# A change to a kernel

A Trainium2 kernel in raw Bass. Each change is traced through the code before it is run; then its result is given, and at the end why.

## The inputs

From the reference program:

~~~python
kernel_name = 'mk_prb_d1_jaxref_r4_0c5936'
_drawn_inputs = setup_inputs
def setup_inputs(seed: int=0):
    np.random.seed(seed)
    _w = jnp.asarray
    def _L0_attn_setup():
        import jax, jax.numpy as jnp
        import numpy as np
        HIDDEN = 512
        KEY = 512
        EPS = 1e-05
        key = jax.random.key(seed)
        k1, k2, k3 = jax.random.split(key, 3)
        B, S = (4, 512)
        x = jax.random.normal(k1, (B, S, HIDDEN), dtype=jnp.float32)
        bq = 1.0 / np.sqrt(HIDDEN)
        qkv = jax.random.uniform(k2, (HIDDEN, KEY * 3), minval=-bq, maxval=bq, dtype=jnp.float32)
        bo = 1.0 / np.sqrt(KEY)
        o_proj = jax.random.uniform(k3, (KEY, HIDDEN), minval=-bo, maxval=bo, dtype=jnp.float32)
        gamma = jnp.ones((HIDDEN,), dtype=jnp.float32)
        beta = jnp.zeros((HIDDEN,), dtype=jnp.float32)
        return {'x': x, 'qkv': qkv, 'o_proj': o_proj, 'gamma': gamma, 'beta': beta}
    _L0_attn_in = _L0_attn_setup()
    def _L0_ffn_setup():
        import jax, jax.numpy as jnp
        import numpy as np
        def _sparsify_2to4(h):
            B, S, I = h.shape
            g = h.reshape(B, S, I // 4, 4)
            a = jnp.abs(g)
            _, idx = jax.lax.top_k(a, 2)
            pos = jnp.arange(4)
            mask = (pos == idx[..., 0:1]) | (pos == idx[..., 1:2])
            return (g * mask.astype(g.dtype)).reshape(B, S, I)
        key = jax.random.key(seed)
        k1, k2, k3, k4 = jax.random.split(key, 4)
        B, S, H, I = (4, 512, 512, 2048)
        x = jax.random.normal(k1, (B, S, H), dtype=jnp.float32)
        w_gate = jax.random.normal(k2, (H, I), dtype=jnp.float32) / np.sqrt(H)
        w_up = jax.random.normal(k3, (H, I), dtype=jnp.float32) / np.sqrt(H)
        w_down = jax.random.normal(k4, (I, H), dtype=jnp.float32) / np.sqrt(I)
        return {'x': x, 'w_gate': w_gate, 'w_up': w_up, 'w_down': w_down}
    _L0_ffn_in = _L0_ffn_setup()
    _d = {'L0_attn_x': _L0_attn_in['x'], 'L0_attn_qkv': _L0_attn_in['qkv'], 'L0_attn_o_proj': _L0_attn_in['o_proj'], 'L0_attn_gamma': _L0_attn_in['gamma'], 'L0_attn_beta': _L0_attn_in['beta'], 'L0_ffn_w_gate': _L0_ffn_in['w_gate'], 'L0_ffn_w_up': _L0_ffn_in['w_up'], 'L0_ffn_w_down': _L0_ffn_in['w_down']}
    _x0 = _d['L0_attn_x']
    _d['L0_attn_x'] = jax.random.normal(jax.random.fold_in(jax.random.key(seed), 1), (1, 2048, 512), dtype=_x0.dtype)
    del _x0
    return _d
def setup_inputs(seed=0):
    import zlib
    import numpy as np
    out = dict(_drawn_inputs(seed))
    spreads = {'L0_attn_gamma': (1.0, 0.6), 'L0_attn_beta': (0.0, 0.526)}
    factors = {'L0_attn_qkv': 3.124, 'L0_attn_o_proj': 2.993}
    for name, (base, spread) in spreads.items():
        noise = np.random.default_rng([zlib.crc32(name.encode()), seed]).standard_normal(out[name].shape)
        drawn = base * np.exp(spread * noise) if base else spread * noise
        out[name] = jnp.asarray(drawn.astype(out[name].dtype))
    for name, factor in factors.items():
        out[name] = (out[name] * factor).astype(out[name].dtype)
    return out
~~~

## The kernel

This version passes the check below. Parts that the changes do not touch are left out, as marked.

~~~python
import concourse.bass as bass
from concourse import mybir
from contextlib import ExitStack
ALU = mybir.AluOpType
ACT = mybir.ActivationFunctionType
AX = mybir.AxisListType
F32 = mybir.dt.float32
F32R = mybir.dt.float32r
BF16 = mybir.dt.bfloat16
P = 128
W = 512
EPS = 1e-5
# ... lines 13 to 15 left out
NOP = 7
def attention_ffn(nc, x, x_t, qkv_t, o_proj, gamma, beta, w_units, w_down, out):
    _, S, D = x.shape
    KT = D // P
    NT = S // P
    NCH = S // W
    TC = W // P
    G = 4
    NJ = w_down.shape[0] // (G * P)
# ... lines 25 to 28 left out
    xt_chunks = x_t.rearrange("(k p) (c w) -> c p k w", p=P, w=W)
# ... lines 30 to 36 left out
    NQ = 2 * NJ
    NWU = NQ * 4
    NDU = NJ * 2
    NU = NWU + NDU
    wop_dram = nc.dram_tensor("w_operands", (NWU, P, 2 * NOP * P), F32, kind="Internal").ap()
    dwop_dram = nc.dram_tensor("down_operands", (NJ, 2, P, 2 * 2 * D), F32, kind="Internal").ap()
    def fills(kind, n):
# ... lines 44 to 96 stand in the diff
            return 12
# ... lines 98 to 117 stand in the diff
        ng = len(key_tiles(i))
        return range(0, min(HEAD, ng)) if kind == "head" else range(HEAD, ng)
    for kind, n, k in steps:
        if kind == "row_turn":
            turn_no[kind, n] = len(turn_no)
        elif kind in ("head", "attend"):
# ... lines 124 to 126 left out
        elif kind == "scores":
            for g in range(len(key_tiles(n))):
                prod_no[kind, n, g] = len(prod_no)
# ... lines 130 to 136 stand in the diff
        KB = 1024
        base = (nc.sbuf_base + 31) // 32 * 32
        def at(name, offset, shape, dt):
            return nc.alloc_sbuf_tensor_at(name, shape, dt, offset=base + offset)
        bank = [ctx.enter_context(nc.psum_tensor(f"bank{b}", [P, W], F32)) for b in range(8)]
        prod_bank, turn_bank, o_bank = bank[0:4], bank[4:7], bank[7]
        row_bank = [bank[6], bank[7], bank[4], bank[5]]
# ... lines 144 to 150 stand in the diff
        mu_hi, mu_lo = at("mu_hi", 128 * KB, [P, KT, W], F32R), at("mu_lo", 136 * KB, [P, KT, W], F32R)
        vo_hi, vo_lo = at("vo_hi", 144 * KB, [P, KT, W], F32R), at("vo_lo", 152 * KB, [P, KT, W], F32R)
        zg_hi, zg_lo = at("zg_hi", 160 * KB, [P, KT, W], F32R), at("zg_lo", 168 * KB, [P, KT, W], F32R)
        raw = at("raw", 176 * KB, [P, 2, G * W], F32)
        rows = at("rows", 192 * KB, [P, 2, W], F32)
        pT_hi, pT_lo = at("pT_hi", 196 * KB, [P, PT_RING, W], F32R), at("pT_lo", 200 * KB, [P, PT_RING, W], F32R)
        first_raw = at("first_raw", 144 * KB, [P, 2, G * W], F32)
        xw = at("xw", 80 * KB, [P, TC, D], F32)
# ... lines 159 to 169 stand in the diff
        beats_a, beats_b = at("beats_a", 56 * KB, [P, 2, W], BF16), at("beats_b", 58 * KB, [P, 2, W], BF16)
        beats_c, pair_sum = at("beats_c", 60 * KB, [P, 2, W], BF16), at("pair_sum", 62 * KB, [P, 2, W], BF16)
# ... lines 172 to 177 stand in the diff
        hs_lo = [at(f"hs_lo{r}", o * KB, [P, W], F32R) for r, o in enumerate((156, 158, 92, 94))]
        last_mag = [at(f"last_mag{i}", o * KB, [P, G, W], F32) for i, o in enumerate((128, 64))]
        last_hi = [at(f"last_hi{i}", (o + 8) * KB, [P, G, W], F32R) for i, o in enumerate((128, 64))]
        last_lo = [[at(f"last_lo{i}_{r}", (o + 16 + 2 * r) * KB, [P, W], F32R) for r in range(G)] for i, o in enumerate((128, 64))]
        hid_a = [at(f"hid_a{i}", (176 + 2 * i) * KB, [P, W], F32) for i in range(6)]
# ... lines 183 to 204 left out
        affine_loaded = sem("affine_loaded")
        xw_loaded, xt_loaded = sem("xw_loaded"), [sem(f"xt_loaded{c}") for c in range(NCH)]
        row_stat_stored, spread_loaded = sem("row_stat_stored"), sem("spread_loaded")
        xn_stored = [sem(f"xn_stored{c}") for c in range(NCH)]
        w_loaded = [[sem(f"{m}_loaded{k}") for k in range(KT)] for m in ("wq", "wk", "wv", "wo")]
        w_hi_ready = [sem(f"{m}_hi_ready") for m in ("wq", "wk", "wv", "wo")]
        w_ready = [sem(f"{m}_ready") for m in ("wq", "wk", "wv", "wo")]
        wv_early_ready = sem("wv_early_ready")
        resid_stored = sem("resid_stored")
        rows_loaded = [sem("rows_loaded0"), sem("rows_loaded1")]
        consts_ready, pool_step = sem("consts_ready"), sem("pool_step")
        stats_ready, rstd_ready, rstd2_ready, scale_ready = sem("stats_ready"), sem("rstd_ready"), sem("rstd2_ready"), sem("scale_ready")
        rows_wide_ready, rows_turned = sem("rows_wide_ready"), sem("rows_turned")
        xn_ready, xh_scaled, xh_affine, xh_hi_ready, xh_ready = (sem(n) for n in ("xn_ready", "xh_scaled", "xh_affine", "xh_hi_ready", "xh_ready"))
        turn_full, turn_hi, turn_free = sem("turn_full"), sem("turn_hi"), sem("turn_free")
# ... lines 220 to 226 stand in the diff
        wset_loaded = [sem("wset0_loaded"), sem("wset1_loaded")]
        dw_loaded, acc_loaded, out_stored = sem("dw_loaded"), sem("acc_loaded"), sem("out_stored")
        full = [sem("gate_full"), sem("up_full")]
        kept = [sem("gate_kept"), sem("up_kept")]
        summed = [sem("gate_summed"), sem("up_summed")]
        silu_ready, hid_ready, mag_ready = sem("silu_ready"), sem("hid_ready"), sem("mag_ready")
        pick_step, picked, hs_hi_ready, hs_ready = sem("pick_step"), sem("picked"), sem("hs_hi_ready"), sem("hs_ready")
        last_hs_ready = sem("last_hs_ready")
        down_full, added = sem("down_full"), sem("added")
        PICK = 11
        X_ORDER = (B11, B21, T2, T3, T1, B22, T4)
        F_P1, F_P2, F_P6, F_P7, F_P5, F_P3, F_P4, FILLS = 1, 2, 3, 4, 5, 6, 7, 7
        N_Q = 2 * NQ
        ND = N_Q
# ... lines 241 to 243 left out
        def pool_splits(m, k):
            return m == 2 and k in (0, KT - 1)
        def split_done(m, k):
            if pool_splits(m, k):
                return wv_early_ready, 1 if k == 0 else 2
# ... lines 249 to 260 stand in the diff
        def b_tile(n, r):
            return hid_b[(2 * n + r) % 8]
        def unit_of(d, r):
# ... lines 264 to 269 stand in the diff
            return hs_hi if i < ND - 2 else last_hi[i - (ND - 2)]
        def hs_lo_at(i):
            return hs_lo if i < ND - 2 else last_lo[i - (ND - 2)]
        def down_bank(i, t):
            return bank[((6, 7, 2, 3), (0, 1, 4, 5), (6, 7, 2, 3))[i - (ND - 3)][t] if i >= ND - 3 else 6 + (TC * i + t) % 2]
# ... lines 275 to 279 left out
        def _(sp):
# ... lines 281 to 283 left out
            sp.dma_start(xw[:], x_chunks[0]).then_inc(xw_loaded, 16)
            sp.dma_start(gamma_t[:], gamma).then_inc(affine_loaded, 16)
            sp.dma_start(beta_t[:], beta).then_inc(affine_loaded, 16)
# ... lines 287 to 316 stand in the diff
                    sp.dma_start(dst[:, 0, :], stage_of(d_hi, u)[:].bitcast(F32).rearrange("p r d -> p (r d)")).then_inc(unit_stored[s], 16)
                    sp.dma_start(dst[:, 1, :], stage_of(d_lo, u)[:].bitcast(F32).rearrange("p r d -> p (r d)")).then_inc(unit_stored[s], 16)
                else:
                    dst = wop_dram[u].rearrange("p (h x) -> p h x", h=2)
                    sp.dma_start(dst[:, 0, :], stage_of(u_hi, u)[:].bitcast(F32).rearrange("p o i -> p (o i)")).then_inc(unit_stored[s], 16)
                    sp.dma_start(dst[:, 1, :], stage_of(u_lo, u)[:].bitcast(F32).rearrange("p o i -> p (o i)")).then_inc(unit_stored[s], 16)
            def load_X(p, o, k0, c):
                sp.dma_start(X_raw[o][:], xn_dram[c, k0:k0 + 2].rearrange("k p w -> p k w")).then_inc(X_loaded[3 if o == T3 else o], 16)
            def load_set(n):
                q = n % NQ
                for m in range(4):
                    sp.dma_start(wset[n % 2][:, m, :, :, :].bitcast(F32).rearrange("p h o i -> p (h o i)"),
# ... lines 329 to 345 stand in the diff
            sp.wait_ge(group_attended, len(group_no))
            load_set(1)
            sp.wait_ge(resid_stored, 16 * NT)
            load_down(0)
            sp.dma_start(acc[:], resid_dram[0:2 * TC].rearrange("t p d -> p t d")).then_inc(acc_loaded, 16)
            for n in range(N_Q + 2):
                d = n - 2
                if n == NQ - 1:
                    for c in (2, 3):
                        sp.wait_ge(xn_stored[c], 32)
                    sp.wait_ge(full[1], FILLS * n + F_P1)
                    load_X(1, B11, 0, 2)
                    sp.wait_ge(full[1], FILLS * n + F_P7)
                    load_X(1, T3, 0, 3)
                    sp.wait_ge(full[1], FILLS * n + F_P3)
                    load_X(1, B22, 2, 3)
                    load_X(1, B21, 2, 2)
                if n + 2 < N_Q:
# ... lines 364 to 370 stand in the diff
                        tile = (down_half[d] % 2) * TC + t
                        sp.wait_ge(added, TC * d + t + 1)
                        sp.dma_start(out_tiles[(d // NQ) * 2 * TC + tile], acc[:, tile, :]).then_inc(out_stored, 16)
                    if d == NQ - 1:
                        sp.wait_ge(out_stored, 16 * 2 * TC)
                        sp.dma_start(acc[:], resid_dram[2 * TC:NT].rearrange("t p d -> p t d")).then_inc(acc_loaded, 16)
            sp.wait_ge(out_stored, 16 * NT)
        @block.gpsimd
        def _(pool):
# ... lines 380 to 387 left out
            done = 3
            def small_step(ins):
# ... lines 390 to 392 left out
                pool.wait_ge(pool_step, done)
            for kind, n, k in steps:
                if kind == "x_rstd":
# ... lines 396 to 403 left out
                    small_step(nc.gpsimd.tensor_scalar(norm_var_eps[:, own], norm_var[:, own], EPS, None, ALU.add))
                    nc.gpsimd.tensor_tensor(rstd2[:, own], norm_var_eps[:, own], neg_half[:], ALU.pow).then_inc(rstd2_ready, 1)
                elif kind == "split" and pool_splits(n, k):
                    pool.wait_ge(w_hi_ready[n], k + 1)
                    nc.gpsimd.tensor_tensor(turned[n][1][:, k, :], w_raw(n, k), turned[n][0][:, k, :].bitcast(F32),
# ... lines 409 to 423 stand in the diff
                            nc.gpsimd.tensor_tensor(stage_of(d_lo, u)[:], stage_of(d_raw, u)[:], stage_of(d_hi, u)[:].bitcast(F32),
                                                    ALU.subtract).then_inc(unit_lo, 1)
                        else:
                            nc.gpsimd.tensor_tensor(stage_of(u_lo, u)[:], stage_of(u_raw, u)[:], stage_of(u_hi, u)[:].bitcast(F32),
# ... lines 428 to 434 left out
        def _(pe):
            def three(dst, pairs, **flags):
                for n, ((l_hi, l_lo), (r_hi, r_lo)) in enumerate(pairs):
                    pe.matmul(dst, l_hi, r_hi, start=(n == 0 and flags.get("first", True)), stop=False)
                    pe.matmul(dst, l_hi, r_lo, start=False, stop=False)
                    last = pe.matmul(dst, l_lo, r_hi, start=False, stop=(n == len(pairs) - 1 and flags.get("last", True)))
                return last
            def bank_of_product(no):
                if no >= PROD_RING:
                    pe.wait_ge(prod_free, no - PROD_RING + 1)
                return prod_bank[no % PROD_RING]
            def cols(t, k, a, b):
                return t[0][:, k, a:b], t[1][:, k, a:b]
            def product(kind, n, k, lhs, a, rhs, width=W):
# ... lines 449 to 459 stand in the diff
            def turn_probs(n, g):
                no = turn_no["probs", n, g]
# ... lines 462 to 467 stand in the diff
            def attend_group(n, g):
                keys, slot = key_tiles(n)[g], group_no[n, g] % PT_RING
                pe.wait_ge(turn_free, turn_no["probs", n, g] + 1)
                three(o_bank[:], [((pT_hi[:, slot, b * P:(b + 1) * P], pT_lo[:, slot, b * P:(b + 1) * P]),
                                   (v_hi[g][:, b, :], v_lo[g][:, b, :])) for b, t in enumerate(keys)],
                      first=(g == 0), last=(g == len(key_tiles(n)) - 1)).then_inc(group_attended, 1)
            pe.wait_ge(consts_ready, 2)
            for kind, n, k in steps:
                if kind in ("qk_weight", "vo_weight"):
# ... lines 477 to 481 left out
                    for q in range(KT):
# ... lines 483 to 485 left out
                        for m in together:
                            last = three(dst[m][:], [(cols(turned[left], q, m * P, (m + 1) * P), cols(turned[right], q, 0, W))],
                                         first=(q == 0), last=(q == KT - 1))
# ... lines 489 to 492 left out
                elif kind == "x_turn":
                    for i, row in enumerate((2, 3, 0, 1)):
                        pe.wait_ge(rows_wide_ready, i + 1)
                        for t in range(TC):
                            last = pe.transpose(row_bank[row][:, t * P:(t + 1) * P], rows_wide[:, row, t, :], ident[:])
                        last.then_inc(rows_turned, 1)
                elif kind == "z" and n == 0 and k < 2:
# ... lines 500 to 503 left out
                    for q in range(KT):
                        pe.wait_ge(xh_ready, q + 1)
                        for m in (0, 1):
                            last = three(dst[m][:], [(cols((mu_hi, mu_lo), q, m * P, (m + 1) * P), cols((xT_hi[n], xT_lo[n]), q, 0, W))],
                                         first=(q == 0), last=(q == KT - 1))
                            if q == KT - 1:
                                last.then_inc(prod_full, 1)
                elif kind == "z":
                    pe.wait_ge(prod_free, prod_no["qk_weight", 0, KT - 1] + 1)
                    pe.wait_ge(xh_ready, KT * (n + 1))
                    product(kind, n, k, (mu_hi, mu_lo), k * P, (xT_hi[n], xT_lo[n]))
                elif kind == "v":
                    pe.wait_ge(prod_free, prod_no["vo_weight", 0, KT - 1] + 1)
                    pe.wait_ge(xh_ready, KT * (n + 1))
                    product(kind, n, k, (xT_hi[n], xT_lo[n]), k * P, (vo_hi, vo_lo))
                elif kind == "scores":
                    pe.wait_ge(prod_free, prod_no["z", n // TC, KT - 1] + 1)
# ... lines 521 to 523 left out
                    pe.wait_ge(exp_ready, n + 1)
                    for g in groups_of(kind, n):
                        turn_probs(n, g)
# ... lines 527 to 532 stand in the diff
                            turn_probs(n, g + HEAD)
                        attend_group(n, g)
            pe.wait_ge(prod_free, len(prod_no))
            pe.wait_ge(turn_free, len(turn_no))
            def block_product(m, n, w_op, x_op, dst, first):
                for kt in range(2):
# ... lines 539 to 542 left out
                    last = pe.matmul(dst[:], u[:, 1, :], x_hi, start=False, stop=(kt == 1), skip_group_check=True)
                last.then_inc(full[m], 1)
            def gate_up(n):
                X, Y, Z = bank[0:2], bank[2:4], bank[4:6]
                new_X = n % NQ == 0
                def X_wait(i):
                    if new_X:
                        pe.wait_ge(X_ready, NOP * (n // NQ) + i + 1)
# ... lines 551 to 584 left out
            def bank_free(i, t):
                no, last = TC * i + t, N_Q - 1
# ... lines 587 to 591 left out
                elif i == ND - 2:
                    if t == 0:
                        pe.wait_ge(silu_ready, 4 * last + 3)
                    elif t == 1:
                        pe.wait_ge(hid_ready, 4 * last + 3)
                    else:
                        pe.wait_ge(summed[t - 2], 3 * last + 3)
                else:
                    pe.wait_ge(added, TC * (ND - 3) + t + 1)
            def down(i):
                if i % 2 == 0:
                    pe.wait_ge(dw_loaded, 32 * (i // 2 + 1))
                for t in range(TC):
                    bank_free(i, t)
                    dst = down_bank(i, t)[:]
                    for r in range(G):
                        if t == 0 and i < ND - 2:
                            pe.wait_ge(hs_ready, G * i + r + 1)
# ... lines 610 to 616 stand in the diff
                    last.then_inc(down_full, 1)
            for n in range(N_Q + 2):
                if n < N_Q:
                    gate_up(n)
                if n == 1:
                    pe.wait_ge(rows_ready, NT)
# ... lines 623 to 625 left out
        def _(act):
# ... lines 627 to 631 left out
            def probs_hi(n, g):
                no, gno = turn_no["probs", n, g], group_no[n, g]
# ... lines 634 to 644 left out
            def X_halves(p):
                for i, o in enumerate(X_ORDER):
# ... lines 647 to 650 left out
                    if p:
                        act.wait_ge(full[1], FILLS * (NQ - 1) + i + 1)
# ... lines 653 to 655 left out
            for kind, n, k in steps:
# ... lines 657 to 659 left out
                elif kind == "xh":
                    if (n, k) == (0, 0):
                        act.wait_ge(affine_loaded, 32)
                    act.wait_ge(xh_scaled, 2 * n + k // 2 + 1)
                    affines += 1
# ... lines 665 to 672 stand in the diff
                    dst = {"qk_weight": mu_hi, "vo_weight": vo_hi, "z": zg_hi, "v": v_hi[n]}[kind]
                    act.wait_ge(prod_full, no + 1)
                    if (kind, n, k) == ("v", 2, 0):
                        act.wait_ge(xn_stored[n], 32)
# ... lines 677 to 686 stand in the diff
                        nc.scalar.copy(stage_of(u_hi, u)[:], stage_of(u_raw, u)[:]).then_inc(unit_hi, 1)
                elif kind == "xw_load":
                    act.wait_ge(stats_ready, n)
                    act.dma_start(xw[:], x_chunks[n]).then_inc(xw_loaded, 16)
                elif kind == "row_store":
                    act.wait_ge(turn_free, turn_no["row_turn", n] + 1)
                    act.dma_start(row_stats_dram[n].rearrange("v t p -> (v t) p"), rows_turned_t[0:4 * TC, :]).then_inc(row_stat_stored, 16)
                elif kind == "row_spread":
                    act.wait_ge(row_stat_stored, 16 * n)
# ... lines 696 to 703 stand in the diff
                    for h in range(2):
                        act.dma_start(xt_raw[n][h][:], xt_chunks[n][:, 2 * h:2 * h + 2, :]).then_inc(xt_loaded[n], 16)
                elif kind == "xn_store":
                    for h in range(2):
                        act.wait_ge(xn_ready, 2 * n + h + 1)
                        act.dma_start(xn_dram[n, 2 * h:2 * h + 2].rearrange("k p w -> p k w"), xt_raw[n][h][:]).then_inc(xn_stored[n], 16)
# ... lines 710 to 794 left out
        def _(dve):
            made = [0]
            def step(ins):
                made[0] += 1
                ins.then_inc(vec_step, 1)
                return made[0]
            def probs_lo(n, g):
                no = turn_no["probs", n, g]
# ... lines 803 to 806 left out
            def row_over(c, row):
                src = row_bank[row][:].rearrange("p (o w) -> p o w", o=1) if c == 0 else spread[c][:, row:row + 1, :]
                return src.broadcast_to((P, 2, W))
# ... lines 810 to 833 left out
            for kind, n, k in steps:
# ... lines 835 to 844 left out
                elif kind == "x_stats":
                    dve.wait_ge(vec_step, stats_made)
                    for t in range(TC):
                        last = nc.vector.bn_aggr(mean_var[:, n * TC + t, :], stats[:, t, :])
                    last.then_inc(stats_ready, 1)
                elif kind == "x_scale":
# ... lines 851 to 853 left out
                    done = step(nc.vector.scalar_tensor_tensor(out=shift, in0=mean_var[:, own, 0], scalar=-1.0, in1=rstd,
# ... lines 855 to 859 left out
                    dve.wait_ge(vec_step, done)
                    nc.vector.tensor_tensor(row_stat[:, n, 3, :, 0], shift, rstd2[:, own], ALU.mult).then_inc(scale_ready, 1)
                elif kind == "x_rows":
                    dve.wait_ge(scale_ready, 1)
                    for row in (2, 3, 0, 1):
                        nc.vector.tensor_scalar(rows_wide[:, row, :, :], row_stat[:, 0, row, :, :].broadcast_to((P, TC, P)), 1.0, None,
                                                ALU.mult).then_inc(rows_wide_ready, 1)
                elif kind == "xh_pre":
                    dve.wait_ge(xt_loaded[n], 32)
                    if n:
# ... lines 870 to 880 stand in the diff
                    t = xt_raw[n][k]
                    done = step(nc.vector.tensor_tensor(t[:], t[:], row_over(n, 0), ALU.mult))
                    dve.wait_ge(vec_step, done)
                    nc.vector.tensor_tensor(t[:], t[:], row_over(n, 1), ALU.add).then_inc(xn_ready, 1)
                elif kind == "row_turn":
                    no = turn_no[kind, n]
                    dve.wait_ge(turn_full, no + 1)
                    if n >= 2:
                        dve.wait_ge(row_stat_stored, 16 * (n - 1))
                    nc.vector.tensor_copy(rows_turned_t[0:4 * TC, :], turn_bank[no % TURN_RING][0:4 * TC, 0:P]).then_inc(turn_free, 1)
                elif kind == "xh":
                    dve.wait_ge(xh_hi_ready, KT * n + k + 1)
                    nc.vector.tensor_tensor(xT_lo[n][:, k, :], xh_raw[n][:, k, :], xT_hi[n][:, k, :].bitcast(F32),
                                            ALU.subtract).then_inc(xh_ready, 1)
                elif kind in ("qk_weight", "vo_weight", "z", "v"):
                    no = prod_no[kind, n, k]
# ... lines 897 to 899 left out
                    if (kind, n, k) == ("v", NCH - 1, 0):
                        dve.wait_ge(xn_stored[n], 32)
                    nc.vector.tensor_tensor(dst_lo[:, k, :], prod_bank[no % PROD_RING][:], dst_hi[:, k, :].bitcast(F32),
                                            ALU.subtract).then_inc(prod_free, 1)
                elif kind == "scores":
                    groups, slot, parts = key_tiles(n), n % 2, 0
# ... lines 906 to 912 stand in the diff
                        dve.wait_ge(prod_full, no + 1)
                        full_w = len(keys) * P - (P if g == len(groups) - 1 else 0)
                        if full_w:
                            last = nc.vector.tensor_scalar(raw[:, slot, g * W:g * W + full_w], src[:, 0:full_w], 1.0, None, ALU.mult,
                                                           ALU.max, accum_out=part_max[:, slot, parts:parts + 1])
                            parts += 1
                            if g < len(groups) - 1:
                                last.then_inc(prod_free, 1)
                    diagonal = raw[:, slot, n * P:(n + 1) * P]
                    nc.vector.tensor_tensor(diagonal, src[:, full_w:full_w + P], causal[:], ALU.add).then_inc(prod_free, 1)
                    dve.wait_ge(prod_free, prod_no[kind, n, len(groups) - 1] + 1)
                    done = step(nc.vector.reduce_max(part_max[:, slot, parts:parts + 1], diagonal, AX.X))
                    dve.wait_ge(vec_step, done)
                    done = step(nc.vector.reduce_max(row_max[:, slot:slot + 1], part_max[:, slot, 0:parts + 1], AX.X))
                    dve.wait_ge(vec_step, done)
                    nc.vector.tensor_scalar(neg_max[:, slot:slot + 1], row_max[:, slot:slot + 1], -SCALE, None,
                                            ALU.mult).then_inc(max_ready, 1)
# ... lines 930 to 962 left out
            def add_down(i, t):
                no, d = TC * i + t, down_half[i]
# ... lines 965 to 1082 left out
def kernel(**inputs):
# ... lines 1084 to 1104 left out
    for name in INPUTS:
        a = np.ascontiguousarray(laid[name])
        arrays[name] = a
        args.append(nc.dram_tensor(name, a.shape, mybir.dt.from_np(a.dtype), kind="ExternalInput").ap())
# ... lines 1109 to 1112 left out
~~~

## The check

Each version is built for the chip and then run in the instruction-level simulator with its race detector on. The run must end, and the outputs must be finite and agree with the reference within bounds. A version can fail by a data race, a semaphore race, a deadlock, NaN or inf, wrong values, a read of memory that it has not written, or a refusal by the build. The simulator fills memory that was never written with NaN and refuses most reads of bytes that still belong to an earlier tile.

## Change 1, to the kernel above

~~~diff
--- before.py
+++ after.py
@@ -44,53 +44,61 @@
         return [(kind, n, k) for k in range(KT)]
     qk, vo = fills("qk_weight", 0), fills("vo_weight", 0)
     xh, z, v = ([fills(kind, c) for c in range(NCH)] for kind in ("xh", "z", "v"))
-    x_stats, x_rstd, x_scale, xh_pre, row_turn, xw_load, row_store, row_spread, xt_load, xn_store = (
-        [(kind, c, 0) for c in range(NCH)] for kind in ("x_stats", "x_rstd", "x_scale", "xh_pre", "row_turn", "xw_load", "row_store",
+    x_stats, x_rstd, x_scale, row_turn, xw_load, row_store, row_spread, xt_load, xn_store = (
+        [(kind, c, 0) for c in range(NCH)] for kind in ("x_stats", "x_rstd", "x_scale", "row_turn", "xw_load", "row_store",
                                                         "row_spread", "xt_load", "xn_store"))
-    stat, xn = [fills("stat", c) for c in range(NCH)], [fills("xn", c)[0:2] for c in range(NCH)]
+    stat = [fills("stat", c) for c in range(NCH)]
+    xh_pre, xn = ([fills(kind, c)[0:2] for c in range(NCH)] for kind in ("xh_pre", "xn"))
     exp = [("exp", n, 0) for n in range(NT)]
     split = [fills("split", m) for m in range(4)]
     steps = [step for k in range(KT) for step in (split[0][k], split[1][k])]
     steps += [*stat[0], x_stats[0], qk[0], qk[1], split[2][0], split[3][0], x_rstd[0], qk[2], split[2][1], split[3][1], qk[3],
               xw_load[1], split[2][2], split[3][2], split[2][3], split[3][3], x_scale[0], ("x_rows", 0, 0), vo[0], vo[1], ("x_turn", 0, 0),
-              xh_pre[0], vo[2], xh[0][0], stat[1][0], xh[0][1], stat[1][1], vo[3], xh[0][2], stat[1][2], xh[0][3], stat[1][3],
-              x_stats[1], x_rstd[1], *z[0][0:2], xn[0][0], xw_load[2], x_scale[1], xn[0][1], z[0][2], z[0][3], row_turn[1], row_store[1],
-              ("PACE", 0, 0)]
-    steps += [*stat[2], x_stats[2], x_rstd[2], v[0][0], ("scores", 0, 0), exp[0], row_spread[1], v[0][1], xw_load[3],
-              v[0][2], xn_store[0]]
+              *xh_pre[0], vo[2], xh[0][0], stat[1][0], xh[0][1], stat[1][1], vo[3], xh[0][2], stat[1][2], xh[0][3], stat[1][3],
+              x_stats[1], x_rstd[1], *z[0][0:2], xn[0][0], xw_load[2], x_scale[1], z[0][2], z[0][3], row_turn[1], row_store[1], xn[0][1]]
+    steps += [v[0][0], ("scores", 0, 0), row_spread[1], exp[0], *stat[2], x_stats[2], x_rstd[2], v[0][1], xw_load[3], v[0][2], xn_store[0],
+              ("RUN", 0, 0)]
     before = {7: [z[2][0], *z[2][1:4]]}
-    between = {3: [*z[1][0:3], z[1][3], v[1][1]],
-               11: [*z[3], *v[3]]}
-    beside = {0: [v[0][3], exp[1], x_scale[2], xh_pre[1], *xh[1][0:2]],
-              1: [exp[2], *xh[1][2:4], v[1][0], row_turn[2], row_store[2]],
-              2: [exp[3], *stat[3], x_stats[3], x_rstd[3]],
-              3: [v[1][2], exp[4], *xn[1], xt_load[2], x_scale[3], row_turn[3], xn_store[1], row_spread[2], row_store[3]],
-              4: [v[1][3], exp[5], xh_pre[2], *xh[2][0:2]],
-              5: [exp[6], *xh[2][2:4]],
-              6: [exp[7], *xn[2]],
-              7: [exp[8], xn_store[2], ("PACE", 1, 0)],
-              8: [v[2][0], row_spread[3], xt_load[3], v[2][1]],
-              9: [v[2][2], xh_pre[3], *xh[3][0:2]],
-              10: [v[2][3], *xh[3][2:4], *xn[3], xn_store[3]]}
+    between = {3: [*z[1], *v[1][0:2]],
+               7: [("RUN", 0, 1), ("RUN", 1, 0)],
+               11: [*z[3], *v[3], ("RUN", 2, 0)]}
+    beside = {0: [xh_pre[1][0], exp[1], v[0][3], xh_pre[1][1]],
+              1: [exp[2], *xh[1]],
+              2: [exp[3], x_scale[2], row_turn[2], row_store[2]],
+              3: [v[1][2], exp[4], *stat[3], x_stats[3], x_rstd[3], *xn[1], xt_load[2], xn_store[1], row_spread[2]],
+              4: [v[1][3], exp[5], *xh_pre[2]],
+              5: [exp[6], *xh[2], x_scale[3], row_turn[3], row_store[3]],
+              6: [exp[7]],
+              7: [exp[8], *xn[2]],
+              8: [xn_store[2], v[2][0], v[2][1], ("RUN", 1, 1)],
+              9: [row_spread[3], xt_load[3], v[2][2], *xh_pre[3]],
+              10: [v[2][3], *xh[3], *xn[3], xn_store[3]],
+              NT - 2: [("RUN", 2, 1)]}
     for i in range(NT):
         steps += [*before.get(i, []), ("head", i, 0)]
         if i >= 1:
             steps.append(("rows_store", i - 1, 0))
         steps += between.get(i, [])
-        if i == TC * (NCH - 1) - 1:
-            steps.append(("PACE", 2, 0))
         if i + 1 < NT:
             steps.append(("scores", i + 1, 0))
             if ("exp", i + 1, 0) not in beside.get(i, []) and i < 8:
                 steps.append(("exp", i + 1, 0))
-        if i == NT - 2:
-            steps.append(("PACE", 3, 0))
         steps += [*beside.get(i, []), ("attend", i, 0)]
         if i + 1 < NT:
             steps.append(("rows_load", i + 1, 0))
     def key_tiles(i):
         return [range(g, min(g + TC, i + 1)) for g in range(0, i + 1, TC)]
-    RUNS = ((0, 24), (24, NU))
+    last_chunk = [(24, 28), (56, 60), (88, 92), (120, 124)]
+    RUNS = ((0, 20, 2, [*last_chunk, (180, 188)]), (20, 26, 1, last_chunk), (26, NU, 1, [(128, 132), (136, 140), (144, 148), (152, 156)]))
+    RINGS = 5
+    run_of, slot_of, use_of, uses = {}, {}, {}, [0] * RINGS
+    uses_after = []
+    for r, (first, last, _, places) in enumerate(RUNS):
+        for u in range(first, last):
+            run_of[u], slot_of[u] = r, (u - first) % len(places)
+            use_of[u] = uses[slot_of[u]]
+            uses[slot_of[u]] += 1
+        uses_after.append(list(uses))
     def passes(step):
         kind, n, _ = step
         if kind in ("qk_weight", "vo_weight", "z", "v"):
@@ -98,20 +106,20 @@
         if kind in ("scores", "attend"):
             return 3 * (n + 1)
         return 0
-    def paced(a, b, run):
-        first, last = run
-        total, count = sum(passes(step) for step in steps[a:b]), last + 2 - first
+    def paced(some, r):
+        first, last, lag, _ = RUNS[r]
+        total, count = sum(passes(step) for step in some), last + lag + 1 - first
         placed, gone, done = [], 0, 0
-        for step in steps[a:b]:
+        for step in some:
             placed.append(step)
             gone += passes(step)
             while done < count and done * total < gone * count:
-                placed.append(("unit", first + done, run is RUNS[1]))
+                placed.append(("unit", first + done, r))
                 done += 1
         return placed
-    marks = [steps.index(("PACE", i, 0)) for i in range(4)]
-    steps = [*steps[:marks[0]], *paced(marks[0] + 1, marks[1], RUNS[0]), *steps[marks[1] + 1:marks[2]],
-             *paced(marks[2] + 1, marks[3], RUNS[1]), *steps[marks[3] + 1:]]
+    for r in range(len(RUNS)):
+        a, b = steps.index(("RUN", r, 0)), steps.index(("RUN", r, 1))
+        steps = [*steps[:a], *paced(steps[a + 1:b], r), *steps[b + 1:]]
     HEAD = 2
     turn_no, prod_no, split_no, group_no = {}, {}, {}, {}
     def groups_of(kind, i):
@@ -130,7 +138,7 @@
         elif kind in ("qk_weight", "vo_weight", "z", "v"):
             prod_no[kind, n, k] = len(prod_no)
             split_no[kind, n, k] = len(split_no)
-    PROD_RING, TURN_RING, PT_RING, STAGES = 4, 3, 2, 4
+    PROD_RING, TURN_RING, PT_RING = 4, 3, 2
     with ExitStack() as ctx:
         def sem(name):
             return ctx.enter_context(nc.semaphore(name))
@@ -144,7 +152,7 @@
         xT_hi = [at(f"xT_hi{c}", 8 * c * KB, [P, KT, W], F32R) for c in range(NCH)]
         xT_lo = [at(f"xT_lo{c}", (32 + 8 * c) * KB, [P, KT, W], F32R) for c in range(NCH)]
         xt_raw = [[at(f"xt_raw{c}_{h}", o * KB, [P, 2, W], F32) for h, o in enumerate(pair)]
-                  for c, pair in enumerate(((8, 12), (180, 188), (80, 84), (120, 124)))]
+                  for c, pair in enumerate(((8, 12), (16, 20), (80, 84), (120, 124)))]
         xh_raw = [at(f"xh_raw{c}", (32 + 8 * c) * KB, [P, KT, W], F32) for c in range(NCH)]
         v_hi = [at(f"v_hi{c}", (64 + 8 * c) * KB, [P, TC, D], F32R) for c in range(NCH)]
         v_lo = [at(f"v_lo{c}", (96 + 8 * c) * KB, [P, TC, D], F32R) for c in range(NCH)]
@@ -159,11 +167,10 @@
         rows_wide = at("rows_wide", 88 * KB, [P, 4, TC, P], F32)
         spread = [None, at("spread", 112 * KB, [P, 4, W], F32), None, at("spread_last", 88 * KB, [P, 4, W], F32)]
         spread[2] = spread[1]
-        def stages(name, inside, shape, dt):
-            return [[at(f"{name}{run}{s}", (o + inside) * KB, shape, dt) for s, o in enumerate(places)]
-                    for run, places in enumerate(((24, 56, 88, 120), (128, 136, 144, 152)))]
-        u_hi, u_lo, u_raw = stages("u_hi", 0, [P, NOP, P], F32R), stages("u_lo", 4, [P, NOP, P], F32R), stages("u_raw", 4, [P, NOP, P], F32)
-        d_hi, d_lo, d_raw = stages("d_hi", 0, [P, 2, D], F32R), stages("d_lo", 4, [P, 2, D], F32R), stages("d_raw", 4, [P, 2, D], F32)
+        def stages(name, part, shape, dt):
+            return [[at(f"{name}{r}_{i}", place[part] * KB, shape, dt) for i, place in enumerate(run[3])] for r, run in enumerate(RUNS)]
+        u_hi, u_lo, u_raw = stages("u_hi", 0, [P, NOP, P], F32R), stages("u_lo", 1, [P, NOP, P], F32R), stages("u_raw", 1, [P, NOP, P], F32)
+        d_hi, d_lo, d_raw = stages("d_hi", 0, [P, 2, D], F32R), stages("d_lo", 1, [P, 2, D], F32R), stages("d_raw", 1, [P, 2, D], F32)
         X_hi = [at(f"X_hi{o}", 8 * o * KB, [P, 2, W], F32R) for o in range(NOP)]
         X_lo = [at(f"X_lo{o}", (8 * o + 4) * KB, [P, 2, W], F32R) for o in range(NOP)]
         X_raw = [at(f"X_raw{o}", (8 * o + 4) * KB, [P, 2, W], F32) for o in range(NOP)]
@@ -172,6 +179,7 @@
         wset = [at("wset0", 128 * KB, [P, 4, 2, NOP, P], F32R), at("wset1", 64 * KB, [P, 4, 2, NOP, P], F32R)]
         acc = at("acc", 96 * KB, [P, 2 * TC, D], F32)
         dw = at("dw", 112 * KB, [P, 2, 2, 2, D], F32R)
+        dw_last = at("dw_last", 0, [P, 2, 2, 2, D], F32R)
         g_sum = [at(f"g_sum{i}", (160 + 2 * i) * KB, [P, W], F32) for i in range(4)]
         mag = at("mag", 168 * KB, [P, G, W], F32)
         hs_hi = at("hs_hi", 168 * KB, [P, G, W], F32R)
@@ -220,7 +228,7 @@
         prod_full, prod_hi, prod_free = sem("prod_full"), sem("prod_hi"), sem("prod_free")
         vec_step = sem("vec_step")
         max_ready, exp_ready, group_attended, rows_ready = sem("max_ready"), sem("exp_ready"), sem("group_attended"), sem("rows_ready")
-        unit_loaded, unit_stored = [sem(f"unit_loaded{s}") for s in range(STAGES)], [sem(f"unit_stored{s}") for s in range(STAGES)]
+        unit_loaded, unit_stored = [sem(f"unit_loaded{s}") for s in range(RINGS)], [sem(f"unit_stored{s}") for s in range(RINGS)]
         unit_step, unit_summed, unit_hi, unit_lo = sem("unit_step"), sem("unit_summed"), sem("unit_hi"), sem("unit_lo")
         X_loaded = [sem(f"X_loaded{o}") for o in (0, 1, 2)] + [sem("X_loaded_b12")]
         X_summed, X_hi_ready, X_ready = sem("X_summed"), sem("X_hi_ready"), sem("X_ready")
@@ -249,12 +257,10 @@
             return w_ready[m], k if m == 2 else k + 1
         def is_down(u):
             return u >= NWU
-        def run_of(u):
-            return RUNS[1] if u >= RUNS[1][0] else RUNS[0]
-        def in_run(u, run):
-            return RUNS[run][0] <= u < RUNS[run][1]
+        def in_run(u, r):
+            return RUNS[r][0] <= u < RUNS[r][1]
         def stage_of(buffers, u):
-            return buffers[0 if u < RUNS[0][1] else 1][u % STAGES]
+            return buffers[run_of[u]][slot_of[u]]
         last_turn = {i: turn_no["probs", i, len(key_tiles(i)) - 1] + 1 for i in range(NT)}
         def a_tile(n, r):
             return hid_a[(2 * n + r) % 6]
@@ -264,6 +270,8 @@
             n = 2 * (d // 2) + r // 2
             return a_tile(n, r % 2) if d % 2 == 0 else b_tile(n, r % 2)
         down_half = [*range(ND - 2), ND - 1, ND - 2]
+        def dw_at(j):
+            return dw if j < ND // 2 - 1 else dw_last
         def mag_at(i):
             return mag if i < ND - 2 else last_mag[i - (ND - 2)]
         def hs_hi_at(i):
@@ -287,30 +295,27 @@
             for k in range(KT):
                 sp.dma_start(w_raw(2, k), qkv_tiles[2, k]).then_inc(w_loaded[2][k], 16)
                 sp.dma_start(w_raw(3, k), o_proj_tiles[k]).then_inc(w_loaded[3][k], 16)
-            for c in (0, 1):
-                if c == 1:
-                    sp.wait_ge(w_ready[0], KT)
-                    sp.wait_ge(w_ready[1], KT)
-                for h in range(2):
-                    sp.dma_start(xt_raw[c][h][:], xt_chunks[c][:, 2 * h:2 * h + 2, :]).then_inc(xt_loaded[c], 16)
+            for h in range(2):
+                sp.dma_start(xt_raw[0][h][:], xt_chunks[0][:, 2 * h:2 * h + 2, :]).then_inc(xt_loaded[0], 16)
             for n in range(2):
                 sp.dma_start(rows[:, n, :], x_tiles[n]).then_inc(rows_loaded[n], 16)
+            sp.wait_ge(prod_full, prod_no["qk_weight", 0, KT - 1] + 1)
+            for h in range(2):
+                sp.dma_start(xt_raw[1][h][:], xt_chunks[1][:, 2 * h:2 * h + 2, :]).then_inc(xt_loaded[1], 16)
+            sp.wait_ge(rows_turned, 4)
             def load_unit(u):
-                s = u % STAGES
-                if u == 0:
-                    sp.wait_ge(prod_full, prod_no["qk_weight", 0, KT - 1] + 1)
-                    sp.wait_ge(rows_turned, 4)
-                if u == RUNS[1][0]:
+                s = slot_of[u]
+                if u == RUNS[2][0]:
                     sp.wait_ge(prod_full, prod_no["z", NCH - 1, KT - 1] + 1)
                     sp.wait_ge(prod_full, prod_no["v", NCH - 1, KT - 1] + 1)
-                if u >= STAGES:
-                    sp.wait_ge(unit_stored[s], 32 * (u // STAGES))
+                if use_of[u]:
+                    sp.wait_ge(unit_stored[s], 32 * use_of[u])
                 if is_down(u):
                     sp.dma_start(stage_of(d_raw, u)[:], down_units[(u - NWU) // 2, (u - NWU) % 2]).then_inc(unit_loaded[s], 16)
                 else:
                     sp.dma_start(stage_of(u_raw, u)[:, 0:4, :], w_units[u]).then_inc(unit_loaded[s], 16)
             def store_unit(u):
-                s = u % STAGES
+                s = slot_of[u]
                 sp.wait_ge(unit_lo, u + 1)
                 if is_down(u):
                     dst = dwop_dram[(u - NWU) // 2, (u - NWU) % 2].rearrange("p (h x) -> p h x", h=2)
@@ -329,17 +334,18 @@
                                  wop_dram[4 * q + m]).then_inc(wset_loaded[n % 2], 16)
             def load_down(j):
                 for h in range(2):
-                    sp.dma_start(dw[:, h, :, :, :].bitcast(F32).rearrange("p s r d -> p (s r d)"), dwop_dram[j % NJ, h]).then_inc(dw_loaded, 16)
+                    sp.dma_start(dw_at(j)[:, h, :, :, :].bitcast(F32).rearrange("p s r d -> p (s r d)"), dwop_dram[j % NJ, h]).then_inc(dw_loaded, 16)
             for kind, n, k in steps:
                 if kind == "unit":
-                    if n == RUNS[k][0]:
+                    first, last, lag, _ = RUNS[k]
+                    if n == first:
                         load_unit(n)
-                    if in_run(n - 2, k):
-                        store_unit(n - 2)
+                    if in_run(n - lag - 1, k):
+                        store_unit(n - lag - 1)
                     if in_run(n + 1, k):
                         load_unit(n + 1)
-            for s in range(STAGES):
-                sp.wait_ge(unit_stored[s], 32 * ((NU - 1 - s) // STAGES + 1))
+            for s in range(RINGS):
+                sp.wait_ge(unit_stored[s], 32 * uses[s])
             load_set(0)
             sp.wait_ge(rows_ready, NT)
             sp.dma_start(resid_dram[NT - 1], rows[:, (NT - 1) % 2, :]).then_inc(resid_stored, 16)
@@ -364,7 +370,10 @@
                     sp.wait_ge(full[1], FILLS * (n + 1))
                     load_set(n + 2)
                 if d >= 0 and d % 2 == 1 and d + 1 < ND:
-                    sp.wait_ge(down_full, TC * (d + 1))
+                    if d + 1 == ND - 2:
+                        sp.wait_ge(full[1], FILLS * (N_Q - 1) + F_P2)
+                    else:
+                        sp.wait_ge(down_full, TC * (d + 1))
                     load_down((d + 1) // 2)
                 if d >= 0 and d % NQ >= NQ - 2:
                     for t in range(TC):
@@ -409,15 +418,15 @@
                                             ALU.subtract).then_inc(wv_early_ready, 1)
                 elif kind == "unit":
                     if in_run(n, k) and not is_down(n):
-                        s, t = n % STAGES, stage_of(u_raw, n)
-                        pool.wait_ge(unit_loaded[s], 16 * (n // STAGES + 1))
+                        t = stage_of(u_raw, n)
+                        pool.wait_ge(unit_loaded[slot_of[n]], 16 * (use_of[n] + 1))
                         nc.gpsimd.tensor_tensor(t[:, S1, :], t[:, S3, :], t[:, A22, :], ALU.add).then_inc(unit_step, 1)
                         pool.wait_ge(unit_step, 3 * n + 1)
                         nc.gpsimd.tensor_tensor(t[:, S2, :], t[:, S1, :], t[:, A11, :], ALU.subtract).then_inc(unit_step, 1)
                         nc.gpsimd.tensor_tensor(t[:, S3, :], t[:, A11, :], t[:, S3, :], ALU.subtract).then_inc(unit_step, 1)
                         pool.wait_ge(unit_step, 3 * n + 3)
                         nc.gpsimd.tensor_tensor(t[:, S4, :], t[:, A12, :], t[:, S2, :], ALU.subtract).then_inc(unit_summed, 1)
-                    u = n - 1
+                    u = n - RUNS[k][2]
                     if in_run(u, k):
                         pool.wait_ge(unit_hi, u + 1)
                         if is_down(u):
@@ -449,11 +458,16 @@
                 no = prod_no[kind, n, k]
                 three(bank_of_product(no)[:, 0:width], [(cols(lhs, q, a, a + P), cols(rhs, q, 0, width)) for q in range(KT)]
                       ).then_inc(prod_full, 1)
+            def row_bank_free(no):
+                if no < TURN_RING - 1:
+                    pe.wait_ge(xh_scaled, 2)
+                elif no == TURN_RING - 1:
+                    pe.wait_ge(xn_ready, 2)
             def turn_rows(n):
                 no = turn_no["row_turn", n]
                 if no >= TURN_RING:
                     pe.wait_ge(turn_free, no - TURN_RING + 1)
-                pe.wait_ge(xn_ready, 2)
+                row_bank_free(no)
                 pe.wait_ge(scale_ready, n + 1)
                 pe.transpose(turn_bank[no % TURN_RING][0:4 * TC, 0:P], row_stat[:, n, :, :, :].rearrange("p v t o -> p (v t o)"),
                              ident[:]).then_inc(turn_full, 1)
@@ -462,6 +476,7 @@
                 dst_bank = turn_bank[no % TURN_RING]
                 if no >= TURN_RING:
                     pe.wait_ge(turn_free, no - TURN_RING + 1)
+                row_bank_free(no)
                 for b, t in enumerate(key_tiles(n)[g]):
                     last = pe.transpose(dst_bank[:, b * P:(b + 1) * P], raw[:, n % 2, t * P:(t + 1) * P], ident[:])
                 last.then_inc(turn_full, 1)
@@ -527,6 +542,8 @@
                 elif kind == "attend":
                     if n >= 1:
                         pe.wait_ge(rows_ready, n)
+                    else:
+                        pe.wait_ge(xn_ready, 2)
                     pe.wait_ge(prod_free, prod_no["v", n // TC, n % TC] + 1)
                     for g in range(len(key_tiles(n))):
                         if g + HEAD < len(key_tiles(n)):
@@ -610,7 +627,7 @@
                         elif t == 0:
                             pe.wait_ge(last_hs_ready, G * (i - (ND - 2)) + r + 1)
                         s_hi, s_lo = hs_hi_at(i)[:, r, t * P:(t + 1) * P], hs_lo_at(i)[r][:, t * P:(t + 1) * P]
-                        d_h, d_l = dw[:, r // 2, 0, r % 2, :], dw[:, r // 2, 1, r % 2, :]
+                        d_h, d_l = dw_at(i // 2)[:, r // 2, 0, r % 2, :], dw_at(i // 2)[:, r // 2, 1, r % 2, :]
                         pe.matmul(dst, s_hi, d_h, start=(r == 0), stop=False)
                         pe.matmul(dst, s_hi, d_l, start=False, stop=False)
                         last = pe.matmul(dst, s_lo, d_h, start=False, stop=(r == G - 1))
@@ -665,8 +682,8 @@
                     h = xh_raw[n][:, k, :]
                     nc.scalar.activation(h, h, ACT.Identity, bias=beta_t[:, k:k + 1], scale=gamma_t[:, k:k + 1]).then_inc(xh_affine, 1)
                     act.wait_ge(xh_affine, affines)
-                    if (n, k) == (1, 0):
-                        act.wait_ge(xn_stored[0], 32)
+                    if n in (1, 2) and k == 0:
+                        act.wait_ge(xn_stored[n - 1], 32)
                     nc.scalar.copy(xT_hi[n][:, k, :], h).then_inc(xh_hi_ready, 1)
                 elif kind in ("qk_weight", "vo_weight", "z", "v"):
                     no = prod_no[kind, n, k]
@@ -677,10 +694,10 @@
                     if (kind, n, k) == ("v", NCH - 1, 0):
                         act.wait_ge(xn_ready, 2 * NCH)
                     nc.scalar.copy(dst[:, k, :], prod_bank[no % PROD_RING][:]).then_inc(prod_hi, 1)
-                elif kind == "unit" and in_run(n - 1, k):
-                    u = n - 1
+                elif kind == "unit" and in_run(n - RUNS[k][2], k):
+                    u = n - RUNS[k][2]
                     if is_down(u):
-                        act.wait_ge(unit_loaded[u % STAGES], 16 * (u // STAGES + 1))
+                        act.wait_ge(unit_loaded[slot_of[u]], 16 * (use_of[u] + 1))
                         nc.scalar.copy(stage_of(d_hi, u)[:], stage_of(d_raw, u)[:]).then_inc(unit_hi, 1)
                     else:
                         act.wait_ge(unit_summed, u + 1)
@@ -696,8 +713,8 @@
                     if n == 2:
                         act.wait_ge(xn_ready, 2 * n)
                     if n == NCH - 1:
-                        for s in range(STAGES):
-                            act.wait_ge(unit_stored[s], 32 * ((RUNS[0][1] - 1 - s) // STAGES + 1))
+                        for s in range(RINGS):
+                            act.wait_ge(unit_stored[s], 32 * uses_after[1][s])
                     act.dma_start(spread[n][:], row_stats_dram[n].rearrange("v t p -> v (t p)").partition_broadcast(P)).then_inc(spread_loaded, 16)
                 elif kind == "xt_load":
                     act.wait_ge(stats_ready, NCH)
@@ -870,11 +887,10 @@
                         dve.wait_ge(spread_loaded, 16 * n)
                     else:
                         dve.wait_ge(rows_turned, 2)
-                    for h in range(2):
-                        part = xh_raw[n][:, 2 * h:2 * h + 2, :]
-                        done = step(nc.vector.tensor_tensor(part, xt_raw[n][h][:], row_over(n, 2), ALU.mult))
-                        dve.wait_ge(vec_step, done)
-                        nc.vector.tensor_tensor(part, part, row_over(n, 3), ALU.add).then_inc(xh_scaled, 1)
+                    part = xh_raw[n][:, 2 * k:2 * k + 2, :]
+                    done = step(nc.vector.tensor_tensor(part, xt_raw[n][k][:], row_over(n, 2), ALU.mult))
+                    dve.wait_ge(vec_step, done)
+                    nc.vector.tensor_tensor(part, part, row_over(n, 3), ALU.add).then_inc(xh_scaled, 1)
                 elif kind == "xn":
                     if n == 0:
                         dve.wait_ge(rows_turned, 4)
@@ -906,7 +922,7 @@
                     if n >= 2:
                         dve.wait_ge(exp_ready, n - 1)
                     if n == 2 * TC:
-                        dve.wait_ge(xn_stored[1], 32)
+                        dve.wait_ge(unit_stored[4], 32 * uses_after[0][4])
                     for g, keys in enumerate(groups):
                         no = prod_no[kind, n, g]
                         src = prod_bank[no % PROD_RING]
~~~

### Trace

1. Hunks in order.
- Step list: `xh_pre` becomes two steps per chunk. `PACE` becomes `RUN` marks and `RUNS` has three entries with lags 2, 1, 1. `slot_of`, `use_of` and `uses_after` replace `u % STAGES`.
- `paced` takes the lag.
- `STAGES` goes.
- `xt_raw[1]` moves from 180/188 KB to 16/20 KB.
- Stages get separate hi and lo places, with a fifth pair (180, 188).
- `dw_last` is at 0 KB.
- Five `unit_loaded`/`unit_stored` semaphores.
- `in_run`, `stage_of` and `dw_at` follow.
- SP: loads are reordered; slots and waits are rewritten; `load_down` of the last pair waits on `full[1]`.
- Pool: indices and lag.
- PE: `row_bank_free`, an `xn_ready` wait in attend 0, and `dw_at`.
- ACT: `xn_stored` wait for chunks 1 and 2; unit lag; `uses_after[1]` before spread 3.
- DVE: half `xh_pre`; the wait at scores 8 is now on `unit_stored[4]`.

2. Run arithmetic. Width 2048 gives NJ=4, NWU=32, NDU=8, NU=40. Run 0 has units 0..19 and `count` = 20+2+1-0 = 23, so steps 0..22; the last stores unit 19 (`n - lag - 1`). Run 1 has units 20..25 and count 8, steps 20..27, storing 25 last. Run 2 has 26..39 and count 16, steps to 41, storing 39. Since `gone` ends at `total`, `done` reaches `count` in every run. All six marks appear once, in order.

3. Slot reuse, run 0. Step n stores n-3 and then loads n+1, whose slot last held n-4, stored one step earlier. For unit 5: `unit_stored[0]` must reach 32, and unit 0 was stored at step 3, before the load at step 4. For unit 19: slot 4, `use_of` 3, wait 96, after units 4, 9, 14. Uses after run 0 are 4 each. Unit 20 goes to slot 0 with use 4, wait 128, the bytes of unit 15, whose store was issued. Run 1 leaves 6, 6, 5, 5, 4. Unit 26 waits `unit_stored[0]` >= 192. Each slot has at most one load and one store pair outstanding, so full multiples identify the transfer. The Trainium skill's DMA page warns of two transfers in flight sharing a semaphore; the stored wait before each reload prevents that case between successive uses of a slot.

4. Lag. In run 0 ACT makes hi(u) at step u+2 and Pool makes lo(u) at the same step, waiting `unit_hi, u + 1`. In run 0 ACT waits `unit_summed, u + 1`, which Pool incremented two steps earlier. Pool's `3 * n + 1` still counts, because weight units stay consecutive to 31. No cycle appears. Pool operands are all SBUF, and a stage of 7*128*4 = 3584 bytes fits 4 KiB.

5. Does slot 4 hit `raw` (176..192 KB)? Score tile n writes (n+1)*512 bytes into its half: slot 0 reaches 180 KB first at n=8, slot 1 reaches 188 KB first at n=9. DVE at n=8 waits `unit_stored[4]` >= 128, which is all four uses. `("RUN", 0, 1)` stands in `between[7]`, ahead of scores 8, so ACT and Pool emit all of run 0 first. Runs 1 and 2 never use slot 4. Both overlap and deadlock are answered by this.

6. Who used 180/188 before unit 4? Earlier chunk 1 lay there, guarded by `w_ready[0]` and `w_ready[1]`. Unit 4 is loaded after `store_unit(0)`, which waits for Pool and ACT work that follows every weight split.

7. `xt_raw[1]` at 16..24 KB aliases `xT_hi[2]`. ACT's first write for chunk 2 now waits `xn_stored[1]` >= 32, and `xn_store[1]` is in `beside[3]`, before `xh[2]` in `beside[5]`. The load waits for the last `qk_weight` product. Which turned weights lie at 16 KB is in left-out lines; the old wait before 24 and 56 KB was the same product, which agrees with query/key weights there.

8. Unit 3 is loaded earlier than before. The old step 2 ran `store_unit(0)` first; now loads 0..3 need only `prod_full` and `rows_turned` >= 4. Unit 3's raw bytes are 124..128 KB. Could value/output weights be read there by `vo[2]`, `vo[3]`? The placing lines are left out. Printed neighbours there are `v_lo[3]`, `xt_raw[3]` and `dw`, all late. 80..96 KB holds `xw` and `rows_wide` already. Nothing printed shows a conflict, though this remains a risk.

9. Row banks: rows 2, 3, 0, 1 are in banks 4, 5, 6, 7. Turn 0 (`row_turn` 1, bank 4) and turn 1 (bank 5) wait `xh_scaled` >= 2, after both halves have read rows 2 and 3. Turn 2 (bank 6) and attend 0 (bank 7) wait `xn_ready` >= 2. Later turns wait `turn_free`. DVE reaches `xn[0][1]` after `row_turn[1]`, which needs only turn 0, so no cycle forms.

10. Chunk order. `x_scale[2]` follows `x_rstd[2]`. Row store 2 precedes spread 2, and spread 2 waits `xn_ready` >= 4 with `xn[1]` ahead of it. `xt_load[2]` waits `stats_ready` >= 4, and `x_stats[3]` is earlier in `beside[3]`. `row_turn` 3 waits `row_stat_stored` >= 32, met by row store 2. `xh_pre` half k gives `xh_scaled` 2n+k+1, matching ACT's 2n+k//2+1. `xh[1]` precedes `z[1]`; `xh[2]` precedes `z[2]` in `before[7]`. `v[1][0]` in `between[3]` precedes attend 4. `xn[2]` precedes `v[2][0]`, whose `v_lo[2]` aliases spread.

11. Chunk 3 regions: spread 3 waits for 192, 192, 160, 160, 128 on the stored semaphores. `xt_load[3]` follows it on ACT, and DVE's `xh_pre[3]` waits `spread_loaded` 48. That covers 24, 56, 88 and 120 KB. Run 2 waits for the last z and v before touching 128..160 KB.

12. `dw_last` is 16 KiB at 0..16 KB, covering X_hi/X_lo of blocks 0 and 1. It is loaded at n=15 after `full[1]` >= 7*15+2 = 107. `X_halves` uses the same rule, freeing `X_ORDER[0]` = B11 and `[1]` = B21 after fills 1 and 2. `X_loaded` covers blocks 0, 1, 2, so B11, B21 and B22 hold those numbers; that B22 is 2 is not printed. Down 14 and 15 read `dw_last`; down 13 reads `dw`.

13. Could load 7 be confused with load 6 on `dw_loaded`? Down 12 waits 224, and it should run after `gate_up(14)`, before `gate_up(15)`; the line calling it is left out. Then `full[1]` at 107 implies that wait is past. Down 14 waits 256, the sum of eight loads.

14. Weighing: slots, lags, bank guards and aliases each have a closing wait. The riskiest new access is the load into `dw_last` over live X blocks, closed by `full[1]` >= `FILLS * (N_Q - 1) + F_P2` if B11 and B21 are blocks 0 and 1. The early unit 3 load comes next. The forecast is a pass, with a data race as the alternative.

Verdict before the run: it passes the check (chance of passing: 82 in 100).

### Result

The version passed the check. It also gave the right result on a Trainium2 chip.

## Why change 1 passed

A near version deadlocked:

~~~text
DeadlockException: Deadlock detected!
simulate(): machine quiescent with 22 timeline(s) still parked — deadlock:
  core 0 I-2047: parked on SemWait { wait: SyncWait { sync_type: semaphore, id: 158, ant_name: Some("prod_free"), wait_mode: sem_ge_imm, wait_value: Some(47), wait_reg: None }, receive_overhead_ns: 12 }
  core 0 I-414: parked on SemWait { wait: SyncWait { sync_type: semaphore, id: 156, ant_name: Some("prod_full"), wait_mode: sem_ge_imm, wait_value: Some(60), wait_reg: None }, receive_overhead_ns: 0 }
[cut]
~~~

From that version to this one:

~~~diff
--- before.py
+++ after.py
@@ -71,5 +71,5 @@
               6: [exp[7]],
               7: [exp[8], *xn[2]],
-              8: [v[2][0], xn_store[2], v[2][1], ("RUN", 1, 1)],
+              8: [xn_store[2], v[2][0], v[2][1], ("RUN", 1, 1)],
               9: [row_spread[3], xt_load[3], v[2][2], *xh_pre[3]],
               10: [v[2][3], *xh[3], *xn[3], xn_store[3]],
~~~

The ordering of `xn_store[2]` and `v[2][0]` on the scalar queue decides the case. `xt_raw[2]` lies at 80 and 84 KB, the bytes of `v_hi[2]`, so for `("v", 2, 0)` the ACT code runs `act.wait_ge(xn_stored[n], 32)` before its copy. The only increments of `xn_stored[2]` come from the two DMAs that ACT itself issues in `xn_store`. The entry `8: [xn_store[2], v[2][0], v[2][1], ("RUN", 1, 1)]` issues them first. Before the change, `xn_store[2]` stood even earlier, in `beside[7]`.

The near version put `v[2][0]` ahead of `xn_store[2]`, so ACT waited for increments that its own later instructions would start. Counting `prod_no` in step order gives `v[2][0]` number 46. In `attend` 8, PE runs `pe.wait_ge(prod_free, prod_no["v", n // TC, n % TC] + 1)`, a wait for 47, which is product 46 freed: the value in the message. That wait comes before scores 10 on PE, whose product 50 would need the same value. `prod_full` 60 belongs to `z[3][3]`, number 59, likely the SP wait in `load_unit(26)`. The message names neither engine nor step; the values fit this chain.

The rule comes from the code: a wait on a queue must not precede, on that queue, the only instruction that meets it.

The trace in hindsight. The forecast was right, but the decisive order was never tested. Step 10 notes that `xn[2]` precedes `v[2][0]` and stops there; the pair `xn_store[2]` and `v[2][0]` with `xn_stored[2]` is absent, and step 14 puts the risk at `dw_last`. Steps 7 and 8 rest on left-out lines for the weight places, step 12 on the unprinted number of B22, and step 13 on the unprinted call of `down`. The pass shows no race in the simulator for the early load of unit 3 or for `dw_last`.

To carry over. When steps of a shared schedule move, list for each engine the waits whose only increments that same engine issues, here `xn_stored[2]` on ACT, and check that the issuing step still comes first.
